# A change to a kernel

A Trainium2 kernel in raw Bass. Each change is traced through the code before it is run; then its result is given, and at the end why.

## The inputs

From the reference program:

~~~python
kernel_name = 'mk_decoder_preln_d2_seqx_r4_7f8960'
~~~

The reference program's inputs, by name, type and shape:

~~~text
x: float32 [16, 512, 256]
ctx_1024: float32 [16, 64, 256]
fside_BxSxS2_0: float32 [16, 512, 64]
mask_BxSxS2_bf1: bool [16, 512, 64]
mask_BxSxS2_ik1: int32 [16, 512, 64]
L0_attn_norm_w: float32 [256]
L0_attn_A_w: float32 [256, 256]
L0_attn_A_b: float32 [256]
L0_attn_B_w: float32 [256, 256]
L0_attn_C_w: float32 [256, 256]
L0_attn_D_w: float32 [256, 256]
L0_attn_out_w: float32 [256, 256]
L0_attn_out_b: float32 [256]
L0_xattn_Wq: float32 [256, 256]
L0_xattn_bq: float32 [256]
L0_xattn_Wk: float32 [256, 256]
L0_xattn_bk: float32 [256]
L0_xattn_Wv: float32 [256, 256]
L0_xattn_bv: float32 [256]
L0_xattn_Wo: float32 [256, 256]
L0_xattn_bo: float32 [256]
L0_ffn_W: float32 [256, 256]
L0_ffn_b: float32 [256]
L0_ffn_V_r: float32 [256, 32]
L0_ffn_C: float32 [256, 32]
L1_attn_W_ih: float32 [80, 256]
L1_attn_W_hh: float32 [80, 20]
L1_attn_b_ih: float32 [80]
L1_attn_b_hh: float32 [80]
L1_attn_W_mu: float32 [3, 20]
L1_attn_b_mu: float32 [3]
L1_attn_W_sig: float32 [1, 20]
L1_attn_b_sig: float32 [1]
L1_xattn_wq_k: float32 [256, 256]
L1_xattn_wq_b: float32 [256]
L1_xattn_wk_k: float32 [256, 256]
L1_xattn_wk_b: float32 [256]
L1_xattn_wv_k: float32 [256, 256]
L1_xattn_wv_b: float32 [256]
L1_xattn_wo_k: float32 [256, 256]
L1_xattn_wo_b: float32 [256]
L1_ffn_w_router: float32 [8, 256]
L1_ffn_w_fc: float32 [8, 128, 256]
L1_ffn_w_proj: float32 [8, 256, 128]
~~~

## The kernel

This version passes the check below. Parts that the changes do not touch are left out, as marked.

~~~python
from contextlib import ExitStack
import concourse.bass as bass
from concourse import mybir
ALU = mybir.AluOpType
ACT = mybir.ActivationFunctionType
F32 = mybir.dt.float32
BF16 = mybir.dt.bfloat16
I32 = mybir.dt.int32
AX_X = mybir.AxisListType.X
P = 128
B, S, D = 16, 512, 256
SK, H = 64, 16
GB = 4
NC_, NG = S // P, B // GB
NT = GB * P
# ... lines 16 to 19 left out
NE = 8
STEPS = P // NG
EPS = 1e-5
FMAX = 3.3895313892515355e38
VW = 2 * HD + 2
# ... lines 25 to 36 stand in the diff
    if stage < 2:
        return 0, stage, 2 * r + lane, 2 * stage + r, 2 * stage + r
    if stage == NC_ + 1:
        n = 3 * NG * lane + r
        return 1, NC_ - 1, 2 * r + 1 - lane, n, LAYER0_UNITS[lane] + n
    if lane == 0:
        return 0, stage, r, NG * (stage - 1) + r, NG * (stage - 1) + r
# ... lines 44 to 51 stand in the diff
    def __init__(self, lane, sb, sem):
        name, self.first = f"ln{lane}", LAYER0_UNITS[lane]
        self.stats, self.mv = sb(f"{name}_stats", [P, GB, 6]), sb(f"{name}_mv", [P, GB, 2])
# ... lines 55 to 61 left out
    def before(self, layer, n, k):
        return 4 * n + k if layer == 0 else 4 * self.first + 2 * n + k - 4
    def before_small(self, layer, n, k):
        return 26 * n + (0, 11, 16, 21)[k] if layer == 0 else 26 * self.first + 10 * n + 5 * (k - 4)
    def before_roots(self, layer, n, k):
        return 5 * n + (0, 2, 3, 4)[k] if layer == 0 else 5 * self.first + 3 * n + k - 4
# ... lines 68 to 76 left out
class Position:
    def __init__(self, lane, sb, sem):
        name = f"pos{lane}"
        self.x3_load, self.x5_store = sem(f"{name}_x3_load"), sem(f"{name}_x5_store")
# ... lines 81 to 108 left out
def norm_steps(k, after, rms=False):
# ... lines 110 to 118 left out
def attention_steps(l, k, one_bank=True):
# ... lines 120 to 146 left out
    before = [[], [], [], [("tanh", 0)], [("u", 0)], [("tanh", 1)], [("tanh", 2)], [("tanh", 3)]]
# ... lines 148 to 158 left out
    steps += norm_steps(2, [("add", 0), ("add", 1)])
# ... lines 160 to 166 left out
def row_steps():
    steps = [("pe", "rows", i, 1.3, []) for i in range(NG)]
    steps += [("dve", "rows", 5, 1.0, [("rows", 3)]), ("act", "rows", 4, 0.25, [("rows", 5)]), ("pe", "rows", 6, 0.4, [("rows", 4)]),
              ("act", "rows", 7, 0.3, [("rows", 6)]), ("dve", "rows", 8, 0.45, [("rows", 7)]), ("pe", "rows", 9, 0.3, [("rows", 8)]),
              ("dve", "rows", 10, 0.6, [("rows", 9), ("rows", 4)])]
    return steps
def layer1_steps(c, rows, one_bank, behind=None):
    steps = row_steps() if rows else []
    steps += [("sp", "loadx3", 0, 0.1, [])]
    part = 0.26 + 0.085 * (c + 1)
    for b in range(GB):
        steps += [("act", "square", b, part, [("rows", 10)]), ("act", "weight", b, part, [("square", b)])]
# ... lines 179 to 187 left out
    steps += [("dve", "size", 0, 0.15, [("squares", GB - 1)]), ("pool", "root", 8, 1.0, [("size", 0)])]
    steps += [("dve", "x4", h, 0.95, [("root", 8), ("ctx", c)]) for h in range(2)]
    steps += [("sp", "history", 9, 0.1, [("ctx", c)])]
    steps += norm_steps(4, [("x4", 0), ("x4", 1)]) + attention_steps(1, 4, one_bank)
    steps += [("sp", "loadc", 0, 0.1, [("gate", 7), ("pv", 7)])]
    steps += norm_steps(5, [("add", 0), ("add", 1)])
    steps += [("sp", "store", 0, 0.1, [("norm", 11)])]
    steps += [("pe", "router", 0, 2.4, [("land", 11)] + ([(behind, "slot", 0)] if behind is not None else [])), ("dve", "router", 1, 0.4, [("router", 0)]),
# ... lines 196 to 215 stand in the diff
            ("dve", "mleaky", k, 0.3, [("mrelu", k)]),
            ("act", "msquare", k, 0.3, [("mleaky", k), ("mexpert", k - 2)]),
            ("pe", "mexpert", k, 0.5, [("msquare", k), ("madd", k - 1)]),
            ("dve", "madd", k, 0.42, [("mexpert", k), ("mscatter", k - OUT_SLOTS)]),
            ("pool", "mscatter", k, 1.3, [("madd", k)])]
    return steps
def lstm_steps(count):
    steps = [("pool", "slots", k, 0.55, [("gates", 8 * k - 13)]) for k in range(count // 8)]
    for s in range(count):
        steps += [("pe", "gates", s, 0.34, [("state", s - 1), ("slots", s // 8)]), ("act", "tanh", s, 0.23, [("gates", s)]),
                  ("dve", "cell", s, 0.5, [("tanh", s)]), ("act", "tcell", s, 0.15, [("cell", s)]),
                  ("dve", "state", s, 0.4 if s % 8 < 7 else 0.75, [("tcell", s)])]
    return steps
# ... lines 229 to 236 stand in the diff
def planned_at(stage, rows, spread, window):
    recurrence, lead = P // bodies(stage), PACE[stage][0]
    streams = {0: layer0_steps() if stage < NC_ else [], 2: lstm_steps(recurrence) if 1 <= stage <= NC_ else []}
    if stage < 2:
        streams[1] = layer0_steps()
    elif stage <= NC_:
        streams[1] = layer1_steps(stage - 2, rows, False)
    elif stage == NC_ + 1:
# ... lines 245 to 251 stand in the diff
            needs = [(stream, x[0], 2 * x[1] + 1 if x[0] in HALVED else x[1]) if len(x) == 2 else x for x in needs if x[-1] >= 0]
            halves = 2 if family in HALVED else 1
            for index in range(halves * index, halves * index + halves):
                key = (stream, family, index)
# ... lines 256 to 259 left out
    for key, (engine, takes, needs) in list(steps.items()):
        if key[1] in ("square",) and (1, "rows", 10) in steps:
            needs = [x for x in needs if x[1] != "rows"] + [(1, "rows", 10)]
        elif key[1] == "square":
            needs = [x for x in needs if x[1] != "rows"]
# ... lines 265 to 275 left out
    while waiting:
        best = None
        for key in waiting:
# ... lines 279 to 281 left out
            ready = max([end[x] + (HOPS[steps[x][0]] if steps[x][0] != engine else 0.1) for x in needs], default=0.0)
            rank = remaining(key) + lead * key[0]
            if key[0] == 2:
# ... lines 285 to 291 stand in the diff
                best = offer
        key = best[3]
        engine, takes, _ = steps[key]
# ... lines 295 to 297 left out
        if engine not in ("dma", "clock"):
            order.append((engine, *key))
    kept, last = [], 0.0
    for who, *key in order:
        key = tuple(key)
        if who == "pe":
            gap = start[key] - last
            if gap > IDLE and stage in WARM and (stage <= NC_ or not rows or last > end[1, "wturn", 0]):
                kept += [("pe", 3, "warm", i) for i in range(int(gap * FILL / 0.22))]
# ... lines 307 to 309 left out
PLANS = {(stage, rows): planned(stage, rows) for stage in range(NC_ + 3) for rows in (False, True)
         if 2 <= stage < NC_ + 2 or not rows}
def positions(lane, c, n):
    return sum(range(1, c + 1)) * NG + (c + 1) * (n - NG * c) if lane else NC_ * n
def histories(lane, i, c, n):
# ... lines 315 to 317 left out
    return (sum(k // 2 + 1 for k in range(c)) * NG + even * (n - NG * c), sum((k + 1) // 2 for k in range(c)) * NG + odd * (n - NG * c))[i % 2]
def unit_number(lane, c, g, n):
    return NG * c + g if c == NC_ - 1 else n
# ... lines 321 to 324 left out
def run_stages(engine, name, step, lstm_step, expert_step, totals):
    def body(stage, r, rows=False):
        for who, stream, family, index in PLANS[stage, rows]:
            if who == name and stream == 2:
                c, per_body = stage - 1, P // bodies(stage)
                lstm_step(family, index, c, per_body * r, P * c + per_body * r, P * c // 8 + per_body // 8 * r)
# ... lines 331 to 339 stand in the diff
    for stage in range(2):
        body(stage, 0)
        with engine.Fori(1, bodies(stage)) as r:
            body(stage, r)
    for stage in range(2, NC_ + 2):
        if stage >= NC_:
            totals(stage - NC_)
        body(stage, 0, rows=True)
        if stage <= NC_:
# ... lines 349 to 356 stand in the diff
    with ctx:
        def sb(name, shape, dt=F32):
            return ctx.enter_context(nc.sbuf_tensor(name, shape, dt))
# ... lines 360 to 363 left out
        x3_dram = nc.dram_tensor("x3_dram", [B, S, D], F32, kind="Internal").ap()
        xln_dram = nc.dram_tensor("xln_dram", [B, S, D], F32, kind="Internal").ap()
        k_dram = nc.dram_tensor("k_dram", [2, P, NH, B, SK], F32, kind="Internal").ap()
        v_dram = nc.dram_tensor("v_dram", [2, B, P, NP * VW], F32, kind="Internal").ap()
        id_dram = nc.dram_tensor("id_dram", [ID_ROWS, 2], I32, kind="Internal").ap()
        x5_dram = nc.dram_tensor("x5_dram", [NC_, B, P, 2 * D], F32, kind="Internal").ap()
        ident = sb("ident", [P, P])
# ... lines 371 to 373 left out
        rank = sb("rank", [P, NE])
        neghalf = sb("neghalf", [P, GB])
        ones_row = sb("ones_row", [1, NE])
# ... lines 377 to 383 stand in the diff
        below = sb("below", [P, P])
        wA = sb("wA", [P, NH, D])
# ... lines 386 to 406 left out
        R = sb("R", [P, B, 3 * P])
# ... lines 408 to 439 left out
        xw = [whole(w) for w in (wA, wB, wC, wD, wOut, wF, wQ[0], wO[0])]
        parts = lambda w: [w[:, i:i + 2 * D] for i in range(0, 4 * D, 2 * D)]
        xw += parts(xin[0].rearrange("p b d -> p (b d)"))
        xg = tD + [sb(f"xg{i}", [P, 2 * D])[:, :] for i in range(2, TILE_SLOTS)]
        xid = [sb(f"xid{i}", [P, 2], I32) for i in range(TILE_SLOTS)]
        xgT = [sb(f"xgT{i}", [P, D]) for i in range(2)]
        xh = [sb(f"xh{i}", [P, P]) for i in range(2)]
        xq = [sb(f"xq{i}", [P, P]) for i in range(2)]
        xy = [sb(f"xy{i}", [P, D]) for i in range(OUT_SLOTS)]
        ctxA = xln[1][:, :, :, :].rearrange("p i b d -> p (i b d)").rearrange("p (h b k) -> p h b k", h=NH, b=B)
        kv_w = [(tiles[l].xres[:, 0:NH, :], tiles[l].xres[:, NH:2 * NH, :]) for l in range(2)]
        once = tiles[0].xnat
        nobody = tiles[1].xnat[:, :, :].rearrange("p b d -> p (b d)")[:, 0:ID_ROWS // P].bitcast(I32)
        tok32 = tiles[1].xnat[:, 3, 0:2 * NC_ * B].rearrange("p (c b k) -> p c b k", c=NC_, b=B)
# ... lines 454 to 456 left out
        KT = [tiles[l].scratch[:, 0:NH * B * SK].rearrange("p (h b k) -> p h b k", h=NH, b=B) for l in range(2)]
        p0 = ps("p0", [P, 3 * NT])
        p1 = ps("p1", [P, 4 * NT])
        pg = ps("pg", [P, NT])
        cell, ukept, tcell = (pg[0:B, j * P:j * P + PE_] for j in range(1, 4))
# ... lines 462 to 464 left out
        banks = [[p0[:, j * NT:(j + 1) * NT] for j in range(3)], [p1[:, j * NT:(j + 1) * NT] for j in range(4)]]
        t_bank = [pb, qb]
        px = qc
        one_bank = lambda l, layer, c: l == 0 or (layer == 1 and c == NC_ - 1)
        o_of = lambda l, layer, c: t_bank[l] if one_bank(l, layer, c) else px
# ... lines 470 to 478 stand in the diff
            sem(n) for n in ("w_load", "prep_in", "prep_pe", "prep_ev", "prep_v", "prep_done"))
        k_store = sem("k_store")
        v_store = [sem(f"v_store{i}") for i in range(GB)]
        scans = [Scan(lane, sem) for lane in range(2)]
        po = [Position(lane, sb, sem) for lane in range(2)]
        l_in, l_pe, l_tanh, l_u, l_c, l_tc, l_h, l_t, l_out = (
            sem(n) for n in ("l_in", "l_pe", "l_tanh", "l_u", "l_c", "l_tc", "l_h", "l_t", "l_out"))
        z_pe, z_exp, z_land, z_small = (sem(n) for n in ("z_pe", "z_exp", "z_land", "z_small"))
        r_pe, r_small, r_exp, r_oh, rank_pe, rank_small, counts_done = (
            sem(n) for n in ("r_pe", "r_small", "r_exp", "r_oh", "rank_pe", "rank_small", "counts_done"))
        ids_store = sem("ids_store")
        table_small = sem("table_small")
        m_in, m_rows = ([sem(f"{n}{i}") for i in range(TILE_SLOTS // 2)] for n in ("m_in", "m_rows"))
        m_take, m_turned, m_landed, m_hidden, m_leaked, m_acted, m_expert, m_added, m_give = (
            sem(n) for n in ("m_take", "m_turned", "m_landed", "m_hidden", "m_leaked", "m_acted", "m_expert", "m_added", "m_give"))
        o_store = [sem(f"o_store{i}") for i in range(OUT_SLOTS)]
# ... lines 495 to 497 left out
        loads = [
            (ident[:, :], a["c_ident"]), (tri[:, :], a["c_tri"]), (headmask[:, :], a["c_headmask"]),
            (rank[:, :], a["c_rank"]), (posl, a["c_posl"]),
# ... lines 501 to 530 left out
        def _(sp):
# ... lines 532 to 547 left out
            for i in range(GB):
                sp.wait_ge(v_store[i], 16 * (2 * B // GB))
# ... lines 550 to 573 left out
            def load_history(lane, i, c, g, n):
# ... lines 575 to 581 left out
                if positive(used):
                    sp.wait_ge(po[lane].context, used)
                sp.dma_start(xln[lane][:, i % 2, :, :], unit(xln_dram, i, g)).then_inc(po[lane].history[i % 2], 16)
            def sp_step(lane, layer, family, index, c, g, n, m):
# ... lines 586 to 592 left out
                elif family == "store":
                    sp.wait_ge(ln[lane].normed_act, ln[lane].before(1, n, 5) + 1)
                    sp.wait_ge(ln[lane].normed_dve, ln[lane].before(1, n, 5) + 1)
                    sp.dma_start(x5_dram[c, bass.ds(GB * g, GB), :, 0:D].rearrange("b t d -> t b d"), tiles[lane].xres[:, :, :]).then_inc(po[lane].x5_store, 16)
                    sp.dma_start(x5_dram[c, bass.ds(GB * g, GB), :, D:2 * D].rearrange("b t d -> t b d"), tiles[lane].xnat[:, :, :]).then_inc(po[lane].x5_store, 16)
                elif family == "loadx3":
                    if positive(n):
                        sp.wait_ge(po[lane].x5_store, 32 * n)
                    for k in range(2):
                        sp.wait_ge(scans[k].x3_store, 16 * (LAYER0_UNITS[k] if k else chunks_done(k, c)))
                    sp.dma_start(tiles[lane].xres[:, :, :], unit(x3_dram, c, g)).then_inc(po[lane].x3_load, 16)
                elif family == "history" and index < NC_:
                    load_history(lane, index, c, g, n)
# ... lines 606 to 617 left out
            def load_experts(first):
                for q in (first, first + 1):
                    s = q % TILE_SLOTS
                    if q >= TILE_SLOTS:
                        sp.wait_ge(m_expert, q - TILE_SLOTS + 1)
                        sp.wait_ge(o_store[(q - TILE_SLOTS) % OUT_SLOTS], 16 * ((q - TILE_SLOTS) // OUT_SLOTS + 1))
                    j = q - max(x for x in FIRST_TILE if x <= q)
                    which = sp.value_load(tile_i[0:1, 0, j:j + 1], min_val=0, max_val=NE - 1)
                    start = sp.value_load(tile_i[0:1, 1, j:j + 1], min_val=0, max_val=ID_ROWS - P)
                    sp.dma_start(xid[s][:, :], id_dram[bass.ds(start, P), :]).then_inc(m_in[s // 2], 16)
                    sp.dma_start(xw[s][:, 0:D].rearrange("p (h n) -> p h n", h=NH), halves(a["w_fc"])[:, :, bass.ds(which * P, P)]
# ... lines 629 to 645 stand in the diff
            for i in range(OUT_SLOTS):
                sp.wait_ge(o_store[i], 16 * ((FIRST_TILE[-1] - i + OUT_SLOTS - 1) // OUT_SLOTS))
        @block.tensor
        def _(pe):
            pe.wait_ge(w_load, NLOAD)
            for h in range(NH):
                pe.matmul(banks[0][0][:, h * D:(h + 1) * D], once[0:32, 3, h * P:(h + 1) * P], once[0:32, 2, :],
                              start=True, stop=True)
            pe.matmul(banks[0][1], tri[0:1, :], posl[0:1, :, :].rearrange("p c t -> p (c t)"), start=True, stop=True)
            pe.transpose(banks[0][2][:, 0:P], tri[:, :], ident[:, :]).then_inc(prep_pe, 1)
            n = 0
            for l in range(2):
                for m in range(NH):
                    for j in range(2):
                        if n >= 2:
                            pe.wait_ge(prep_ev, n - 1)
                        for k in range(NH):
                            i = pe.matmul(banks[1][n % 2], kv_w[l][0][:, k, m * P:(m + 1) * P],
# ... lines 664 to 748 left out
            def pe_lstm(family, s, c, time, k, pieces):
# ... lines 750 to 752 left out
                pe.matmul(pg[0:B, 0:80], slots[:, s % STEPS, :], wcat[:, :], start=True, stop=True).then_inc(l_pe, 1)
            def pe_step(lane, layer, family, i_, c, g, n, m):
# ... lines 755 to 798 left out
                elif family == "rows" and i_ < NG:
                    if i_ == 0:
                        pe.wait_ge(l_out, 4 * NG * (c + 1))
                        pe.wait_ge(at[1].o, 2 * GB * (LAYER0_UNITS[1] + NG * c))
                        if c:
                            pe.wait_ge(z_small, 7 * c)
                        if c >= 2:
                            pe.wait_ge(table_small, 11 * (c - 2) + 1)
# ... lines 807 to 810 left out
                elif family == "rows" and i_ == 6:
                    pe.wait_ge(z_small, 7 * c + 3)
                    pe.wait_ge(z_exp, c + 1)
                    pe.transpose(decay_t, decay[:, :], ident[:, :])
                    pe.transpose(drive_t, drive[:, 0, :], ident[:, :]).then_inc(z_pe, 1)
                elif family == "rows":
                    pe.wait_ge(z_small, 7 * c + 4)
                    pe.transpose(mu_p, muT[c % 2][:, :], ident[0:B, 0:B]).then_inc(z_pe, 1)
                elif family == "wturn":
                    if i_ == 0:
                        pe.wait_ge(rank_small, 5 * settled_before(lane, c, g, n))
                        if lane == 0 and g == 1:
                            pe.wait_ge(m_added, FIRST_TILE[1])
                    else:
                        pe.wait_ge(po[lane].landed, positions(lane, c, n) + i_)
                    if i_ == c:
                        pe.wait_ge(po[lane].masked, n + 1)
                    elif i_ == 0:
                        pe.wait_ge(po[lane].acted, 12 * n + 8)
                    for b in range(GB):
                        i = pe.transpose(t_bank[lane][:, b * P:(b + 1) * P], wexp[lane][:, b * (c + 1) * P + i_ * P:b * (c + 1) * P + (i_ + 1) * P], ident[:, :])
                    i.then_inc(po[lane].turned, 1)
                elif family == "ctx":
                    pe.wait_ge(po[lane].landed, positions(lane, c, n) + i_ + 1)
                    pe.wait_ge(po[lane].history[i_ % 2], 16 * (histories(lane, i_, c, n) + i_ // 2 + 1))
# ... lines 836 to 838 left out
                    i.then_inc(po[lane].context, 1)
# ... lines 840 to 846 left out
                elif family == "rank":
                    q = unit_number(lane, c, g, n)
# ... lines 849 to 855 stand in the diff
                    pe.matmul(ranks, every[:, :], wide(counts[:, :]), start=False, stop=False, skip_group_check=True)
                    for b in range(GB - 1):
                        pe.matmul(ranks[:, b + 1:GB, :], every[:, :], chosen[:, b:b + 1, :].broadcast_to([P, GB - 1 - b, NE]),
                                  start=False, stop=False, skip_group_check=True)
# ... lines 860 to 868 stand in the diff
                    pe.wait_ge(m_take, q + 1)
# ... lines 870 to 893 stand in the diff
            act.wait_ge(w_load, NLOAD)
            n = 0
            for l in range(2):
                for m in range(NH):
                    for j in range(2):
                        act.wait_ge(prep_pe, n + 2)
                        act.activation(KT[l][:, m, 8 * j:8 * j + 8, :].rearrange("p b k -> p (b k)"),
                                       banks[1][n % 2], ACT.Identity,
# ... lines 902 to 904 left out
            def act_lstm(family, s, c, time, k, pieces):
                if family == "tanh":
                    act.wait_ge(l_pe, k + s + 1)
                    act.activation(gates[:, 0:80], pg[0:B, 0:80], ACT.Tanh).then_inc(l_tanh, 1)
# ... lines 909 to 911 left out
            def act_step(lane, layer, family, i_, c, g, n, m):
# ... lines 913 to 936 left out
                elif family == "land":
# ... lines 938 to 940 left out
                    act.activation(w.xT[:, h, :], banks[lane][h], ACT.Identity).then_inc(ln[lane].landed, 1)
                elif family == "oland":
                    if i_ == 0:
                        act.wait_ge(t.turns, 6 * m + 4)
                    act.activation(w.xT[:, i_, :], banks[lane][i_], ACT.Identity).then_inc(t.lands, 1)
# ... lines 946 to 961 left out
                elif family == "pland":
# ... lines 963 to 965 left out
                    act.activation(w.exT[:, i_ % 2, :, :], t_bank[lane].rearrange("p (a t) -> p a t", a=4),
                                   ACT.Identity).then_inc(t.exT, 1)
# ... lines 968 to 985 left out
                elif family == "rows" and i_ == 4:
                    act.wait_ge(z_small, 7 * c + 3)
                    act.activation(spread[:, 0, :], z_rows[:, :, 3], ACT.Exp, scale=-1.0).then_inc(z_exp, 1)
                elif family == "rows":
                    act.wait_ge(z_pe, 3 * c + 2)
                    act.activation(decayT[:, :], decay_t, ACT.Identity).then_inc(z_land, 1)
                elif family == "square":
                    p = po[lane]
                    if i_ == 0:
                        act.wait_ge(z_small, 7 * c + 7)
# ... lines 996 to 1005 left out
                elif family == "squares":
                    p = po[lane]
                    width = (c + 1) * P
                    if i_ == 0:
                        act.wait_ge(p.masked, n + 1)
                        if positive(n):
                            act.wait_ge(p.x5_store, 32 * n)
# ... lines 1013 to 1018 left out
                elif family == "wland":
                    p = po[lane]
# ... lines 1021 to 1023 left out
                    elif i_ >= 2:
                        act.wait_ge(p.context, positions(lane, c, n) + i_ - 1)
                    act.activation(wT[lane][i_ % 2], t_bank[lane], ACT.Identity).then_inc(p.landed, 1)
# ... lines 1027 to 1041 stand in the diff
                        act.wait_ge(m_expert, q - 1)
                    act.activation(xq[k % 2][:, :], xh[k % 2][:, :], ACT.Square, scale=0.5).then_inc(m_acted, 1)
            run_stages(act, "act", act_step, act_lstm, act_expert, lambda phase: None)
        @block.vector
        def _(dve):
# ... lines 1047 to 1052 left out
            dve.memset(every[:, :], 1.0)
            dve.memset(counts[:, :], 0.0)
            dve.memset(nobody, T)
            dve.memset(warm[:, :], 1.0)
            dve.memset(carry[:, :, :], 0.0)
            for t in xg[2:]:
# ... lines 1059 to 1069 left out
            dve.wait_ge(w_load, NLOAD)
            for w in (wA, wB, wC, wD):
                for h in range(NH):
# ... lines 1073 to 1079 stand in the diff
            dve.tensor_copy(same[:, :], ident[:, :])
            dve.tensor_scalar(biasA[:, :], biasA[:, :], 0.5, None, ALU.mult)
            dve.tensor_scalar(biasQ[0][:, :], biasQ[0][:, :], -0.25, None, ALU.mult)
# ... lines 1083 to 1088 left out
            dve.tensor_tensor(wF[:, :, :], banks[0][0][:, 0:NH * D].rearrange("p (h n) -> p h n", h=NH), wF[:, :, :],
# ... lines 1090 to 1098 left out
            dve.tensor_copy(irow[:, :], banks[0][1])
            dve.tensor_copy(below[:, :], banks[0][2][:, 0:P])
            dve.tensor_scalar(tok32[:, 0, 0, :], before_p.broadcast_to([P, 2]), -1.0, float(P), ALU.mult, ALU.add).then_inc(prep_in, 1)
            made = 7
            for axis, size in ((0, NC_), (1, B)):
# ... lines 1104 to 1129 left out
            dve.wait_ge(prep_v, 4 * B)
# ... lines 1131 to 1156 left out
            def add_product(l, h, done):
                x = tiles[l].xres[:, 2 * h:2 * h + 2, :]
                dve.tensor_tensor(x, banks[l][h].rearrange("p (b d) -> p b d", b=2), x, ALU.add).then_inc(done, 1)
            def attention_step(l, layer, family, i_, c, n, m):
# ... lines 1161 to 1170 left out
                elif family == "max":
# ... lines 1172 to 1174 left out
                    dve.tensor_reduce(w.mx[:, u % 4, :], banks[l][j].rearrange("p (a k) -> p a k", a=NE), AX_X, ALU.min).then_inc(t.top, 1)
# ... lines 1176 to 1199 left out
            def dve_step(lane, layer, family, i_, c, g, n, m):
# ... lines 1201 to 1203 left out
                elif family == "stat":
# ... lines 1205 to 1210 left out
                    else:
                        if k in (1, 3):
                            dve.wait_ge(l0.x_ready, 4 * n + k + h)
                        elif k == 4:
                            dve.wait_ge(po[lane].x4, 3 * n + h + 2)
# ... lines 1216 to 1246 left out
                elif family == "u":
                    dve.wait_ge(l0.p_ready, 8 * n + 4 * i_ + 2)
                    dve.wait_ge(l0.t_act, 6 * n + 3 * i_ + 1)
                    dve.scalar_tensor_tensor(
                        sU[lane][:, GB * i_:GB * i_ + GB, 1:P + 1], tD[lane].rearrange("p (b t) -> p b t", b=GB), 1.0,
                        banks[lane][1 + i_].rearrange("p (b t) -> p b t", b=GB), ALU.add, ALU.mult).then_inc(l0.u_ready, 1)
# ... lines 1253 to 1299 left out
                elif family == "router":
# ... lines 1301 to 1310 left out
                    dve.scalar_tensor_tensor(lg[:, 2, :, :], lg[:, 1, :, :], 1.0,
                                             rank[:, :].rearrange("p (o e) -> p o e", o=1).broadcast_to([P, GB, NE]),
                                             ALU.is_ge, ALU.mult).then_inc(r_small, 1)
                    dve.wait_ge(r_small, 4 * q + 3)
                    dve.tensor_reduce(lmx[:, 1, :], lg[:, 2, :, :], AX_X, ALU.max).then_inc(r_small, 1)
                    dve.wait_ge(r_small, 4 * q + 4)
# ... lines 1317 to 1323 stand in the diff
                                      ALU.mult).then_inc(rank_small, 1)
                    dve.tensor_reduce(added[:, :], chosen[:, :, :].rearrange("p b e -> p e b"), AX_X, ALU.add).then_inc(rank_small, 1)
                    dve.tensor_copy(tok[:, :, :], tok_all[:, c, bass.ds(GB * g, GB), :]).then_inc(rank_small, 1)
                    dve.wait_ge(rank_small, 5 * q + 2)
                    dve.tensor_reduce(slot_f[:, :], place[:, :, :], AX_X, ALU.add).then_inc(rank_small, 1)
                    dve.tensor_tensor(counts[:, :], counts[:, :], added[:, :], ALU.add).then_inc(counts_done, 1)
                    dve.wait_ge(rank_small, 5 * q + 4)
                    dve.tensor_copy(slot_i[:, :], slot_f[:, :]).then_inc(rank_small, 1)
# ... lines 1332 to 1339 stand in the diff
                                  steps_row[:, 1:2, 0:rooms].broadcast_to([1, NE, rooms]), ALU.is_gt).then_inc(table_small, 1)
                dve.wait_ge(table_small, 11 * phase + 1)
                dve.tensor_reduce(counted[:, 0, :], over, AX_X, ALU.add).then_inc(table_small, 1)
                dve.wait_ge(table_small, 11 * phase + 2)
                dve.tensor_tensor_scan(counted[:, 1, :], ones_row[:, :], counted[:, 0, :], 0.0, ALU.mult, ALU.add).then_inc(table_small, 1)
                dve.tensor_scalar(counted[:, 2, :], counted[:, 0, :], -1.0, float(rooms), ALU.mult, ALU.add).then_inc(table_small, 1)
                dve.wait_ge(table_small, 11 * phase + 4)
                past = mark[:, 0, 0:count * NE].rearrange("p (j e) -> p j e", e=NE)
                skip = mark[:, 1, 0:count * NE].rearrange("p (j e) -> p j e", e=NE)
                by_expert = lambda i: counted[:, i:i + 1, :].broadcast_to([1, count, NE])
                number = steps_row[:, 0, 0:count]
                dve.tensor_tensor(past, number.rearrange("p (j o) -> p j o", o=1).broadcast_to([1, count, NE]), by_expert(1),
                                  ALU.is_ge).then_inc(table_small, 1)
                dve.wait_ge(table_small, 11 * phase + 5)
                dve.tensor_reduce(tile_f[:, 0, 0:count], past, AX_X, ALU.add).then_inc(table_small, 1)
                dve.tensor_tensor(skip, past, by_expert(2), ALU.mult).then_inc(table_small, 1)
                dve.wait_ge(table_small, 11 * phase + 7)
                dve.tensor_reduce(tile_f[:, 1, 0:count], skip, AX_X, ALU.add).then_inc(table_small, 1)
                if phase:
                    pair = FIRST_TILE[phase] // 2 - 1
                    dve.wait_ge(m_in[pair % (TILE_SLOTS // 2)], 96 * (pair // (TILE_SLOTS // 2) + 1))
                dve.tensor_scalar(tile_i[:, 0, 0:count], tile_f[:, 0, 0:count], float(NE - 1), None, ALU.min)
                dve.wait_ge(table_small, 11 * phase + 8)
                dve.tensor_tensor(tile_f[:, 1, 0:count], tile_f[:, 1, 0:count], number, ALU.add).then_inc(table_small, 1)
                dve.wait_ge(table_small, 11 * phase + 9)
                dve.tensor_scalar(tile_i[:, 1, 0:count], tile_f[:, 1, 0:count], float(BASE[phase]), float(P), ALU.add,
# ... lines 1366 to 1382 stand in the diff
                    dve.wait_ge(z_pe, 3 * c + 1)
                    dve.tensor_scalar(decay[:, :], z_rows[:, :, 0], 0.0, None, ALU.max).then_inc(z_small, 1)
                    dve.tensor_scalar(drive[:, 1, :], z_rows[:, :, 1], 0.0, 1.0 / S, ALU.max, ALU.mult)
                    dve.tensor_scalar(drive[:, 0, :], z_rows[:, :, 2], 0.0, tcol[:, 0, c:c + 1], ALU.max, ALU.mult).then_inc(z_small, 1)
                    dve.wait_ge(z_small, done + 2)
                    dve.tensor_tensor(drive[:, 0, :], drive[:, 0, :], drive[:, 1, :], ALU.add).then_inc(z_small, 1)
                elif part == 8:
                    dve.wait_ge(z_land, c + 1)
                    carried = muT[(c + 1) % 2][:, P - 1:P] if c else 0.0
                    dve.tensor_tensor_scan(muT[c % 2][:, :], decayT[:, :], drive_t, carried, ALU.mult, ALU.add).then_inc(z_small, 1)
                else:
                    dve.wait_ge(z_exp, c + 1)
                    dve.tensor_scalar(spread[:, 1, :], spread[:, 0, :], 1.0, 0.5 ** 0.5, ALU.add, ALU.mult).then_inc(z_small, 1)
                    dve.wait_ge(z_small, done + 5)
                    dve.wait_ge(z_pe, 3 * c + 3)
                    if c:
                        dve.wait_ge(po[1].acted, 12 * NG * c)
                    dve.scalar_tensor_tensor(posb[:, :], mu_p, -1.0, spread[:, 1, :], ALU.mult, ALU.mult).then_inc(z_small, 1)
                    dve.tensor_scalar(posa[:, :], spread[:, 1, :], tcol[:, 1, c:c + 1], None, ALU.mult).then_inc(z_small, 1)
# ... lines 1402 to 1426 left out
        def _(pool):
# ... lines 1428 to 1443 left out
            def pool_step(lane, layer, family, i_, c, g, n, m):
# ... lines 1445 to 1447 left out
                if family == "root":
                    if i_ == 8:
                        pool.wait_ge(po[lane].x4, 3 * n + 1)
                        pool.tensor_tensor(po[lane].nrm[:, 1, :], po[lane].nrm[:, 0, :], neghalf[:, :], ALU.pow).then_inc(po[lane].root, 1)
# ... lines 1452 to 1482 left out
                elif family == "ids":
# ... lines 1484 to 1488 left out
                    for b in range(GB):
                        pool.indirect_dma_start(id_dram, bass.IndirectOffsetOnAxis(ap=slot_i[:, b:b + 1], axis=0), tok[:, b, :],
                                                None).then_inc(ids_store, 16)
                elif family == "mask":
                    p = po[lane]
                    pool.wait_ge(p.acted, 12 * n + 8)
                    last = wexp[lane][:, 0:GB * (c + 1) * P].rearrange("p (b i) -> p b i", b=GB)[:, :, c * P:(c + 1) * P]
                    pool.tensor_tensor(last, last, below[:, :].rearrange("p (o t) -> p o t", o=1).broadcast_to([P, GB, P]),
# ... lines 1497 to 1503 stand in the diff
                    if positive(q - TILE_SLOTS + 1):
# ... lines 1505 to 1511 stand in the diff
                    pool.wait_ge(m_added, q + 1)
                    pool.tensor_tensor(held[:, 1 + TILE_SLOTS + k % OUT_SLOTS:2 + TILE_SLOTS + k % OUT_SLOTS], neghalf[0:1, 0:1], neghalf[0:1, 1:2], ALU.mult).then_inc(m_give, 1)
                    pool.indirect_dma_start(rows6, bass.IndirectOffsetOnAxis(ap=xid[s][:, 1:2], axis=0), xy[k % OUT_SLOTS][:, :], None,
                                            bounds_check=T - 1, oob_is_err=False).then_inc(o_store[k % OUT_SLOTS], 16)
            run_stages(pool, "pool", pool_step, pool_lstm, pool_expert, lambda phase: None)
# ... lines 1517 to 1576 left out
~~~

## The check

Each version is built for the chip and then run in the instruction-level simulator with its race detector on. The run must end, and the outputs must be finite and agree with the reference within bounds. A version can fail by a data race, a semaphore race, a deadlock, NaN or inf, wrong values, a read of memory that it has not written, or a refusal by the build. The simulator fills memory that was never written with NaN and refuses most reads of bytes that still belong to an earlier tile.

## Change 1, to the kernel above

~~~diff
--- before.py
+++ after.py
@@ -25,12 +25,13 @@
 LAYER0_UNITS = (12, 4)
 T = NC_ * B * P
 TILE_SLOTS, OUT_SLOTS = 10, 5
-TILES = (40, 24, 24)
-FIRST_TILE = (0, 40, 64, 88)
-SETTLED = (2, 3, NC_)
-ROOM = (32, 16, 16)
-BASE = (0, 304, 464)
-ID_ROWS = 78848
+TILES = (40, 24, 16, 16)
+FIRST_TILE = (0, 40, 64, 80, 96)
+SETTLED = (2 * NG, 3 * NG, 3 * NG + 2, NC_ * NG)
+STORED = (2 * B * P, 3 * B * P, (3 * B + B // 2) * P, T)
+ROOM = (32, 16, 8, 8)
+BASE = (0, 304, 464, 544)
+ID_ROWS = 79872
 def bodies(stage):
     return NG // 2 if stage < 2 or stage > NC_ else NG
 def lane_unit(lane, stage, r):
@@ -44,8 +45,11 @@
     return 1, stage - 2, r, NG * (stage - 2) + r, NG * (stage - 2) + LAYER0_UNITS[1] + r
 def chunks_done(lane, c):
     return 2 * min(c + 1, 2) + (NG * max(c - 1, 0) if lane == 0 else 0)
-def phase_of(c):
-    return max(c - 1, 0)
+def phase_of(q, c):
+    return max(c - 1, 0) if c < NC_ - 1 else 2 + (q >= SETTLED[2])
+def tiles_in(stage, r):
+    phase = 0 if stage == NC_ else 3 if stage > NC_ + 1 else 1 + r
+    return phase, TILES[phase] // (NG if phase == 0 else 1)
 LANES = [[lane_unit(lane, stage, r) for stage in range(NC_ + 2) if lane or stage != NC_ for r in range(bodies(stage))]
          for lane in range(2)]
 class LayerNorm:
@@ -196,20 +200,18 @@
               ("act", "router", 2, 0.15, [("router", 1)]), ("dve", "router", 3, 0.5, [("router", 2)]),
               ("pe", "rank", 0, 0.4, [("router", 3)]), ("dve", "slot", 0, 1.4, [("rank", 0)]), ("pool", "ids", 0, 4.0, [("slot", 0)])]
     return steps
-def bodies_of_tiles(stage):
-    return bodies(stage) if stage <= NC_ + 1 else 1
-def expert_steps(count, every, one_bank):
+def expert_steps(count, every, one_bank, lag):
     steps = []
     for p in range(count // 2):
         steps += [
-            ("clock", "due", p, 2 * every, [("due", p - 1)]),
-            ("sp", "mload", p, 5.6, [("due", p - 1), ("mexpert", 2 * p + 1 - TILE_SLOTS), ("mscatter", 2 * p + 1 - TILE_SLOTS)]),
+            ("clock", "due", p, 2 * every if p else lag, [("due", p - 1)]),
+            ("sp", "mload", p, 5.6, [("due", p), ("mexpert", 2 * p + 1 - TILE_SLOTS), ("mscatter", 2 * p + 1 - TILE_SLOTS)]),
             ("dma", "mids", p, 0.1, [("mload", p)])]
         steps += [("pool", "mgather", k, 1.3, [("mids", p), ("madd", k - TILE_SLOTS)]) for k in (2 * p, 2 * p + 1)]
         steps += [("dma", "mrows", p, 0.1, [("mgather", 2 * p + 1)])]
     for k in range(count):
         steps += [
-            ("pe", "mturn", k, 0.45, [("mrows", k // 2), ("madd" if one_bank else "mland", k - 1)]),
+            ("pe", "mturn", k, 0.45, [("mrows", k // 2), ("mleaky" if one_bank else "mland", k - 1)]),
             ("act", "mland", k, 0.38, [("mturn", k), ("mhidden", k - 2)]),
             ("pe", "mhidden", k, 0.5, [("mland", k), ("mleaky", k - 1)]),
             ("act", "mrelu", k, 0.28, [("mhidden", k), ("msquare", k - 1)]),
@@ -229,8 +231,9 @@
 HOPS = {"pe": 0.15, "act": 0.08, "dve": 0.08, "pool": 0.1, "sp": 0.2, "dma": 7.0, "clock": 0.0}
 PACE = {0: (4.0, 0.4), 1: (16.0, 0.6), 2: (4.0, 0.3), 3: (0.0, 0.4), 4: (-18.0, 0.35), 5: (22.0, 0.4), 6: (0.0, 0.4)}
 HALVED = ("product", "query", "out", "proj", "ffn", "gated", "base")
-TILE_EVERY = {4: 8.5, 5: 9.0, 6: 0.5}
-IDLE, FILL, WARM = 0.3, 0.9, (0, 1, 2, 3, 4, 5, 6)
+TILE_EVERY = (8.5, 4.5, 6.5, 0.5)
+TILE_LAG = (0.5, 3.0, 8.0, 0.1)
+IDLE, FILL, WARM = 0.3, 0.9, (0, 1, 2, 3, 4, 6)
 def planned(stage, rows):
     spreads = range(72, 152, 8) if 1 <= stage <= NC_ else (0,)
     return min((planned_at(stage, rows, spread, window) for spread in spreads for window in (0.2, PACE[stage][1])), key=lambda plan: plan[0])[1]
@@ -245,7 +248,8 @@
         streams[1] = layer1_steps(NC_ - 1, rows, True)
         streams[0] = layer1_steps(NC_ - 1, False, True, behind=1)
     if stage >= NC_:
-        streams[3] = expert_steps(TILES[stage - NC_] // bodies_of_tiles(stage), TILE_EVERY[stage], stage == NC_ + 1)
+        phase, count = tiles_in(stage, 0 if rows else 1)
+        streams[3] = expert_steps(count, TILE_EVERY[phase], stage == NC_ + 1, TILE_LAG[phase])
     steps, after, last = {}, {}, {}
     for stream, found in streams.items():
         for engine, family, index, takes, needs in found:
@@ -285,7 +289,7 @@
                 ready = max(ready, spread * key[2] / recurrence) if key[1] == "gates" else ready
                 rank += 1000.0
             elif key[0] == 3:
-                rank -= 1000.0
+                rank -= 60.0
             begin = max(ready, free.get(engine, 0.0))
             offer = (round(begin / window), -rank, begin, key)
             if best is None or offer < best:
@@ -331,9 +335,8 @@
             elif who == name and family == "warm":
                 step(0, stage, family, index, 0, 0, 0, 0)
             elif who == name and stream == 3:
-                size = TILES[stage - NC_] // bodies_of_tiles(stage)
-                expert_step(family, stage, FIRST_TILE[stage - NC_] + size * r + index,
-                            (FIRST_TILE[stage - NC_] + (size * r if stage > NC_ else 0) + index), r)
+                phase, count = tiles_in(stage, r)
+                expert_step(family, phase, FIRST_TILE[phase] + (count * r if phase == 0 else 0) + index, FIRST_TILE[phase] + index, r)
             elif who == name:
                 layer, c, g, n, m = lane_unit(stream, stage, r)
                 step(stream, layer, family, index, c, g, n, m)
@@ -349,8 +352,9 @@
             with engine.Fori(1, NG) as r:
                 body(stage, r)
         else:
+            totals(2)
             body(stage, 1)
-    totals(2)
+    totals(3)
     body(NC_ + 2, 0)
 def decoder_program(nc, a, out):
     ctx = ExitStack()
@@ -377,7 +381,7 @@
         held = sb("held", [1, 1 + TILE_SLOTS + OUT_SLOTS])
         before = sb("before", [P, P], BF16)
         every = sb("every", [P, P], BF16)
-        first = [sb(f"first{i}", [P, NE], BF16) for i in range(3)]
+        first = [sb(f"first{i}", [P, NE], BF16) for i in range(4)]
         counts = sb("counts", [P, NE], BF16)
         irow = sb("irow", [P, S])
         tcol = sb("tcol", [P, 2, NC_])
@@ -470,9 +474,9 @@
         z_rows = px[:, 0:4 * B].rearrange("p (b j) -> p b j", j=4)
         decay_t, drive_t, mu_p = px[0:B, 64:64 + P], px[0:B, 192:192 + P], px[:, 320:320 + B]
         total_row = px[:, 400:400 + NE]
-        x_turn = lambda stage: pg[:, 0:D] if stage == NC_ + 1 else banks[0][0][:, 0:D]
-        x_hidden = lambda stage: pg[:, 0:P] if stage == NC_ + 1 else banks[0][1][:, 0:P]
-        x_out = lambda stage: pg[:, D:2 * D] if stage == NC_ + 1 else banks[0][2][:, 0:D]
+        x_turn = lambda phase: pg[:, 0:D] if phase in (1, 2) else banks[0][0][:, 0:D]
+        x_hidden = lambda phase: pg[:, 0:P] if phase in (1, 2) else banks[0][1][:, 0:P]
+        x_out = lambda phase: px[:, D:2 * D] if phase in (1, 2) else banks[0][2][:, 0:D]
         ln = [LayerNorm(lane, sb, sem) for lane in range(2)]
         at = [Attention(f"at{i}", sem) for i in range(2)]
         w_load, prep_in, prep_pe, prep_ev, prep_v, prep_done = (
@@ -629,17 +633,18 @@
                                  ).then_inc(m_in[s // 2], 16)
                     sp.dma_start(xw[s][:, D:2 * D], a["w_proj"][:, bass.ds(which, 1), :].rearrange("p o n -> p (o n)")).then_inc(m_in[s // 2], 16)
             for stage in range(NC_ + 3):
-                if stage >= NC_:
-                    phase = stage - NC_
-                    sp.wait_ge(table_small, 11 * (phase + 1))
-                    sp.wait_ge(ids_store, 16 * GB * NG * SETTLED[phase])
-                    sp.wait_ge(po[1].x5_store, 32 * min(NG * SETTLED[phase], 14))
-                    if phase == 2:
-                        sp.wait_ge(po[0].x5_store, 64)
                 for r in range(bodies(stage) if stage < NC_ + 2 else 1):
                     for who, lane, family, index in PLANS[stage, 2 <= stage < NC_ + 2 and r == 0]:
                         if who == "sp" and lane == 3:
-                            load_experts(FIRST_TILE[stage - NC_] + TILES[stage - NC_] // bodies_of_tiles(stage) * r + 2 * index)
+                            phase, count = tiles_in(stage, r)
+                            first_tile = FIRST_TILE[phase] + (count * r if phase == 0 else 0) + 2 * index
+                            if first_tile == FIRST_TILE[phase]:
+                                sp.wait_ge(table_small, 11 * (phase + 1))
+                                sp.wait_ge(ids_store, 16 * GB * SETTLED[phase])
+                                sp.wait_ge(po[1].x5_store, 32 * (8, 12, 13, 14)[phase])
+                                if phase >= 2:
+                                    sp.wait_ge(po[0].x5_store, 32 * (phase - 1))
+                            load_experts(first_tile)
                         elif who == "sp":
                             layer, c, g, n, m = lane_unit(lane, stage, r)
                             sp_step(lane, layer, family, index, c, g, n, m)
@@ -849,7 +854,7 @@
                     pe.wait_ge(r_oh, q + 1)
                     if positive(q):
                         pe.wait_ge(counts_done, q)
-                    phase = phase_of(c)
+                    phase = phase_of(q, c)
                     ranks = t_bank[lane][:, 64:64 + GB * NE].rearrange("p (b e) -> p b e", b=GB)
                     wide = lambda v: v.rearrange("p (o e) -> p o e", o=1).broadcast_to([P, GB, NE])
                     pe.matmul(ranks, before[:, :], chosen[:, :, :], start=True, stop=False, skip_group_check=True)
@@ -860,9 +865,11 @@
                     pe.matmul(ranks, every[:, :], wide(first[phase][:, :]), start=False, stop=True,
                               skip_group_check=True).then_inc(rank_pe, 1)
             def pe_totals(phase):
-                pe.wait_ge(counts_done, NG * SETTLED[phase] + phase)
+                pe.wait_ge(counts_done, SETTLED[phase] + phase)
                 pe.matmul(total_row, every[:, :], counts[:, :], start=True, stop=True).then_inc(rank_pe, 1)
-            def pe_expert(family, stage, q, k, r):
+                if phase == 2:
+                    pe.wait_ge(table_small, 11 * phase + 1)
+            def pe_expert(family, phase, q, k, r):
                 s = k % TILE_SLOTS
                 turns = q // TILE_SLOTS if isinstance(q, int) else r
                 if family == "mturn":
@@ -870,24 +877,26 @@
                     pe.wait_ge(m_rows[s // 2], 32 * turns + 32)
                     if positive(q):
                         pe.wait_ge(m_landed, q)
-                    if stage == NC_ + 1:
-                        pe.wait_ge(m_added, q)
+                    if phase in (1, 2):
+                        pe.wait_ge(m_leaked, q)
+                        if q == FIRST_TILE[1]:
+                            pe.wait_ge(z_small, 7 * NC_)
                     for h in range(NH):
-                        i = pe.transpose(x_turn(stage)[:, h * P:(h + 1) * P], xg[s][:, D + h * P:D + (h + 1) * P], ident[:, :])
+                        i = pe.transpose(x_turn(phase)[:, h * P:(h + 1) * P], xg[s][:, D + h * P:D + (h + 1) * P], ident[:, :])
                     i.then_inc(m_turned, 1)
                 elif family == "mhidden":
                     pe.wait_ge(m_landed, q + 1)
                     if positive(q):
                         pe.wait_ge(m_leaked, q)
                     for h in range(NH):
-                        i = pe.matmul(x_hidden(stage), xw[s][:, h * P:(h + 1) * P], xgT[k % 2][:, h * P:(h + 1) * P],
+                        i = pe.matmul(x_hidden(phase), xw[s][:, h * P:(h + 1) * P], xgT[k % 2][:, h * P:(h + 1) * P],
                                       start=(h == 0), stop=(h == NH - 1))
                     i.then_inc(m_hidden, 1)
                 else:
                     pe.wait_ge(m_acted, 2 * q + 2)
                     if positive(q):
                         pe.wait_ge(m_added, q)
-                    pe.matmul(x_out(stage), xq[k % 2][:, :], xw[s][:, D:2 * D], start=True, stop=True).then_inc(m_expert, 1)
+                    pe.matmul(x_out(phase), xq[k % 2][:, :], xw[s][:, D:2 * D], start=True, stop=True).then_inc(m_expert, 1)
             run_stages(pe, "pe", pe_step, pe_lstm, pe_expert, pe_totals)
         @block.scalar
         def _(act):
@@ -1027,15 +1036,15 @@
                 elif family == "router":
                     act.wait_ge(r_small, 4 * unit_number(lane, c, g, n) + 2)
                     act.activation(lg[:, 1, :, :], lg[:, 0, :, :], ACT.Exp).then_inc(r_exp, 1)
-            def act_expert(family, stage, q, k, r):
+            def act_expert(family, phase, q, k, r):
                 if family == "mland":
                     act.wait_ge(m_turned, q + 1)
                     if positive(q - 1):
                         act.wait_ge(m_hidden, q - 1)
-                    act.activation(xgT[k % 2][:, :], x_turn(stage), ACT.Identity).then_inc(m_landed, 1)
+                    act.activation(xgT[k % 2][:, :], x_turn(phase), ACT.Identity).then_inc(m_landed, 1)
                 elif family == "mrelu":
                     act.wait_ge(m_hidden, q + 1)
-                    act.activation(xh[k % 2][:, :], x_hidden(stage), ACT.Relu).then_inc(m_acted, 1)
+                    act.activation(xh[k % 2][:, :], x_hidden(phase), ACT.Relu).then_inc(m_acted, 1)
                 else:
                     act.wait_ge(m_leaked, q + 1)
                     if positive(q - 1):
@@ -1073,7 +1082,7 @@
                     dve.tensor_scalar(w[:, h, :], w[:, h, :], normw[:, h:h + 1], None, ALU.mult)
             dve.tensor_scalar(wOut[:, :, :], wOut[:, :, :], 0.25, None, ALU.mult)
             dve.tensor_tensor(before[:, :], tri[:, :], ident[:, :], ALU.subtract)
-            for i in range(3):
+            for i in range(4):
                 dve.tensor_scalar(first[i][:, :], rank[:, :], -float(ROOM[i]), float(BASE[i] + NE * ROOM[i]), ALU.mult, ALU.add)
             for i in range(2):
                 dve.tensor_scalar(steps_row[:, i, :], jrow[:, 0, 0:64], float(S * (1, P)[i]), -float((1, P)[i]), ALU.mult, ALU.add)
@@ -1317,7 +1326,7 @@
                     dve.tensor_tensor(chosen[:, :, :], lg[:, 2, :, :], bc(lmx[:, 1, :]), ALU.is_equal).then_inc(r_oh, 1)
                 elif family == "slot":
                     q = unit_number(lane, c, g, n)
-                    dve.wait_ge(rank_pe, q + 1 + phase_of(c))
+                    dve.wait_ge(rank_pe, q + 1 + phase_of(q, c))
                     if positive(q):
                         dve.wait_ge(ids_store, 16 * GB * q)
                     dve.tensor_tensor(place[:, :, :], t_bank[lane][:, 64:64 + GB * NE].rearrange("p (b e) -> p b e", b=GB), chosen[:, :, :],
@@ -1332,8 +1341,8 @@
             def dve_totals(phase):
                 rooms, count = ROOM[phase], TILES[phase]
                 wide = lambda v, x, y: v.rearrange("p (x y) -> p x y", x=x)
-                dve.wait_ge(rank_pe, NG * SETTLED[phase] + phase + 1)
-                if phase < 2:
+                dve.wait_ge(rank_pe, SETTLED[phase] + phase + 1)
+                if phase < 3:
                     dve.memset(counts[:, :], 0.0).then_inc(counts_done, 1)
                 over = mark[:, 0, 0:NE * rooms].rearrange("p (e m) -> p e m", e=NE)
                 dve.tensor_tensor(over, total_row[0:1, :].rearrange("p (e o) -> p e o", o=1).broadcast_to([1, NE, rooms]),
@@ -1366,17 +1375,17 @@
                                   ALU.mult).then_inc(table_small, 1)
                 dve.wait_ge(table_small, 11 * phase + 10)
                 dve.memset(counted[:, 1, 0:1], 0.0).then_inc(table_small, 1)
-            def dve_expert(family, stage, q, k, r):
+            def dve_expert(family, phase, q, k, r):
                 written = q // OUT_SLOTS if isinstance(q, int) else 2 * r + k // OUT_SLOTS
                 if family == "mleaky":
                     dve.wait_ge(m_acted, 2 * q + 1)
-                    dve.tensor_tensor(xh[k % 2][:, :], x_hidden(stage), xh[k % 2][:, :], ALU.add).then_inc(m_leaked, 1)
+                    dve.tensor_tensor(xh[k % 2][:, :], x_hidden(phase), xh[k % 2][:, :], ALU.add).then_inc(m_leaked, 1)
                     return
                 dve.wait_ge(m_expert, q + 1)
                 if positive(q - OUT_SLOTS + 1):
                     dve.wait_ge(m_give, q - OUT_SLOTS + 1)
                     dve.wait_ge(o_store[k % OUT_SLOTS], 16 * written)
-                dve.tensor_tensor(xy[k % OUT_SLOTS][:, :], x_out(stage), xg[k % TILE_SLOTS][:, 0:D], ALU.add).then_inc(m_added, 1)
+                dve.tensor_tensor(xy[k % OUT_SLOTS][:, :], x_out(phase), xg[k % TILE_SLOTS][:, 0:D], ALU.add).then_inc(m_added, 1)
             def position_rows(part, c):
                 done = 7 * c
                 if part == 5:
@@ -1497,7 +1506,7 @@
                                        ALU.mult).then_inc(p.masked, 1)
             rows5 = x5_dram.rearrange("c b t d -> (c b t) d")
             rows6 = out.rearrange("b s d -> (b s) d")
-            def pool_expert(family, stage, q, k, r):
+            def pool_expert(family, phase, q, k, r):
                 s = k % TILE_SLOTS
                 turns = q // TILE_SLOTS if isinstance(q, int) else r
                 if family == "mgather":
@@ -1505,7 +1514,7 @@
                         pool.wait_ge(m_added, q - TILE_SLOTS + 1)
                     pool.wait_ge(m_in[s // 2], 96 * turns + 96)
                     pool.tensor_tensor(held[:, 1 + s:2 + s], neghalf[0:1, 0:1], neghalf[0:1, 1:2], ALU.mult).then_inc(m_take, 1)
-                    stored = SETTLED[stage - NC_] * B * P
+                    stored = STORED[phase]
                     pool.indirect_dma_start(xg[s][:, :], None, rows5[0:stored], bass.IndirectOffsetOnAxis(ap=xid[s][:, 0:1], axis=0),
                                             bounds_check=stored - 1, oob_is_err=False).then_inc(m_rows[s // 2], 16)
                 else:
~~~

### Trace

1. Hunks in order.
- Constants: tiles become (40,24,16,16) with FIRST_TILE ending at 96. `SETTLED` counts units, and `STORED`, `ROOM`, `BASE` and `ID_ROWS` get a fourth phase.
- `phase_of(q, c)` and the new `tiles_in`.
- `expert_steps`: a lag, `due` shifted, and `mturn` planned after `mleaky`.
- Pace: per-phase `TILE_EVERY` and `TILE_LAG`, 5 dropped from `WARM`, priority −60.
- `run_stages`: `totals(2)` between the two bodies of stage 5, `totals(3)` before stage 6.
- `first` has four tiles.
- PSUM: `x_out` moves from `pg` to `px[:, D:2 * D]` in phases 1 and 2.
- SP: the phase waits move to the first load of each phase.
- PE: `pe_totals` waits on `table_small`; `mturn` waits on `m_leaked` and once on `z_small`.
- ACT, DVE and Pool take a phase argument; the memset bound becomes 3; the gather uses `STORED`.

2. Units. B=16, so NG=4, NC_=4 and T=8192. SETTLED = (8,12,14,16). Stage 5 body 0 runs lane 1 g=0 (q=12) and lane 0 g=1 (q=13); body 1 runs q=14 and 15. `totals(2)` therefore follows 14 units and `totals(3)` follows 16. STORED = 4096, 6144, 7168, 8192; units 12 and 13 cover batches 0..7 of c=3, ending at (48+8)*128=7168. Body 1 stores begin at row 7168, outside the phase 2 gather. Closed.

3. Are tile counts sufficient? 4096 tokens need at most 32+8=40 tiles, 2048 need 24, and 1024 need 16. Stage 4 takes 10 per body; stage 5 takes 24 and then 16; stage 6 takes 16. `tiles_in(stage, 0 if rows else 1)` gives phase 1 for the rows plan and phase 2 for the other, matching bodies 0 and 1. Stage 6 gives phase 3 for any r. Every first tile is even, so slot pairs stay aligned.

4. Id regions. A dead tile starts at j + 8*rooms − total. For phase 2 the furthest is 15+64−8=71, so 464+71=535 < 544. For phase 3, 544+71=615 < 624 = 79872/128. `nobody` is 624 columns wide, below `tok32` at column 768. `first` in bf16: 464+8e reaches 520 and 544+8e reaches at most 600. These are multiples of 8, exact where the bf16 spacing is 2 or 4. Closed. The fourth `first` tile adds 16 bytes per partition and is filled by `range(4)`.

5. Semaphore sums.
- `rank_pe` for q=12: 12 ranks + 2 totals + 1 = 15 = q+1+2. For q=14: 14+3+1 = 18 = q+1+3.
- `counts_done` at `pe_totals(2)`: 14 units + 2 memsets = 16 = 14+2. At phase 3: 16+3=19, which needs the memset of phase 2, and `phase < 3` supplies it.
- `dve_totals` increments `table_small` 11 times, so SP waits 11, 22, 33, 44.
- `ids_store` is 64 per unit, equal to 16*GB*SETTLED.
- `po[1].x5_store` reaches 32*13 after body 0 and `po[0]` reaches 32; phase 3 wants 14 and 2. All match.

6. Does rank(12) see the memset of `counts`? The wait is only `counts_done >= 12`, but `r_oh >= 13` comes from DVE after the memset in `dve_totals(1)`. The Trainium skill says the VectorE queue is strict FIFO. rank(14) is covered likewise by `r_oh` 15 after the phase 2 memset. For q=13, `behind=1` plans the lane 0 router after slot 12, so its one-hot follows that counts update.

7. Deadlock at the new SP point? In body 1, SP holds at tile 64 for table 33 and `ids_store` 896. Both come from work whose loads SP issued in body 0 or earlier. `dve_totals(2)` waits pair 31, `m_in[1] >= 96*7`; pairs 1,6,...,31 are seven loads, all in body 0. Phase 3 waits pair 39, `m_in[4] >= 96*8`, also issued. `pe_totals(2)` issues its matmul before waiting for 23, and DVE's `over` needs `rank_pe` 17 from that matmul. No cycle.

8. In stage 5 `pg` now holds only `x_turn` and `x_hidden`, which overlap in columns 0..127. Both engines' reads end before the next PE write. The mexpert of the previous tile no longer touches that bank.

9. `px` columns 256..511 overlap `drive_t`, `mu_p` and `total_row`. At q=40 PE waits `z_small >= 28`. DVE makes seven increments per c, the sixth being the `mu_p` read, so the rows are finished. Could PE wait before issuing rows 9? The plan puts the first gather behind lag 3.0, load 5.6 and two 7.0 hops, over 22 µs, while the row chain is around 10 µs. That order looks safe. Layer 1 at c=3 uses `t_bank` through `one_bank`, not `px`.

10. `total_row` against `x_out`. totals(1) is read before tile 40, because SP waits table 22 first. After totals(2) PE waits for 23, the `over` read, before tile 64 writes. The opposite direction: can totals(2) write `px` while DVE reads tile 63? The `m_added` wait of mexpert(63) is only for 63, and `pe_totals(2)` waits only `counts_done >= 16`. That increment is slot(13) on DVE. If madd(63) precedes slot(13) in the DVE plan, FIFO order closes it; otherwise it is a race. The same holds for tile 79 and slot(15).

11. Tile timing: pair 11 is due at 3+11*9=102 µs and its rows arrive near 124. In phase 2 pair 7 is due at 8+7*13=99, with rows near 121. The slot time depends on attention step costs in lines left out, so the order cannot be computed. Slot(13) is the tail of the lane 0 chain, behind lane 1's slot, with two fp32 units and 24 tiles sharing PE. It is plausibly later than the last add, but this is not proven.

12. Ends: final `o_store[0]` wants 16*20, and 96 tiles put 20 in slot 0; slot 1 wants 19. Dropping 5 from `WARM` removes filler matmuls from stage 5; their target bank is in lines left out. Phase 3 uses lane 0's banks after `ids_store` for all 16 units, so rank and slot have finished with them.

13. Weighing: counts, regions, gathers and `pg` reuse close. The riskiest access is the `total_row` matmul over tile 63's `x_out`. It is closed only by the DVE order of madd before the slot step's `counts_done` increment, and a race is the main alternative. The forecast is a pass with moderate confidence.

Verdict before the run: it passes the check (chance of passing: 62 in 100).

### Result

The version failed with a data race.

~~~text
PsumBankConflict: PSUM bank conflict (core 0): DVE READ(p1) and the earlier PE WRITE(p1) both use PSUM bank 6, partitions 0-31, and nothing orders them: the earlier instruction is PE instruction #7914 and engine DVE is only synchronized with PE instructions through #7913.
Prior Instruction I-12764 :  PE Matmult wait:S[counts_done]>=19 out=[dt.float32@p1_set+1936:[[2048, 128], [1, 8]]] in=[dt.bfloat16@counts_set:[[8, 128], [1, 8]], dt.bfloat16@every_set:[[128, 128], [1, 128]]] start_tensor_calc=True stop_tensor_calc=True tile_size=(128, 128) tile_position=(0, 0)  update:S[rank_pe]++1
Current Instruction I-27475 : DVE TensorTensor wait:S[o_store4]>=240 out=[dt.float32@xy4_set:[[256, 128], [1, 256]]] in=[dt.float32@p1_set+1792:[[2048, 128], [1, 256]], dt.float32@xg9_set:[[512, 128], [1, 256]]] op=AluOpType.add  update:S[m_added]++1
~~~

## Trying a fix

Step 10 names it. `counts_done` 19 is `pe_totals(3)`; `o_store4` 240 with `xg9` is the add of tile 79. Slot 15 precedes that add, so `pe_totals` must itself wait for `m_added`: 80 there, likewise 64 at `totals(2)`, where tile 63 rests only on plan order.

~~~diff
--- before.py
+++ after.py
@@ -867,4 +867,6 @@
             def pe_totals(phase):
                 pe.wait_ge(counts_done, SETTLED[phase] + phase)
+                if phase >= 2:
+                    pe.wait_ge(m_added, FIRST_TILE[phase])
                 pe.matmul(total_row, every[:, :], counts[:, :], start=True, stop=True).then_inc(rank_pe, 1)
                 if phase == 2:
~~~

The new wait puts the `total_row` matmul after every add that reads `x_out` in `px`. Those adds stand in the DVE body before its totals, and the `mexpert` matmuls they need stand before the wait on PE, so no cycle forms. `m_added` cannot pass 64 or 80 until PE moves on. The remaining risk is a later fault in stage 6 or in the final waits that this race hid. Chance of passing: 86 in 100.

The patched version passed the check.

The run confirms that waits for 64 and 80 adds end the reported race and that no deadlock or later fault follows; the patched version was not run on a chip. The patch cures the fault. It gives up the overlap of the totals matmul with the last add of phases 1 and 2, and no part of the change. The failing run, which had no wait for 64, did not report tile 63 against totals(2), so the need of that wait is not proven.

## Why change 1 failed

The rule that decides is bank reuse. The PSUM page of the Trainium skill says that a TensorE write and a VectorE read on one bank and quadrant at once raise `PSUM_COLLISION`, and the data read can be wrong. Columns 400 to 407 also lie inside the product. A chip would be exposed to harm (not run). Before the change, `x_out` in stage 5 was in `pg`, away from `total_row`.

The trace in hindsight. Step 10 reached the place, but the fault was left conditional and then outweighed. Step 11 estimated when rows arrive but never a time for either slot step, and called the favourable order "plausibly later" for slot(13) only. The pair that failed, tile 79 with slot(15), got no argument of its own. Two smaller statements are false, though neither changes the result. Step 7 puts all seven loads of pairs 1, 6, ..., 31 in body 0, but pairs 1, 6, 11 and 16 are tiles of phase 0, loaded in stage 4; all seven are still issued before the wait. Step 9 puts the first gather behind two 7.0 hops, but only one stands before the gather; the second stands between it and the first `mturn`.

The printed code offered no ordering to lean on. `expert_steps` has no need that names a slot step, `("dve", "slot", 0, 1.4, [("rank", 0)])` names no `madd`, and the change sets `rank -= 60.0`. In the failing version no wait in `pe_totals` names `m_added`, and the wait of `mexpert` for tile 79 covers only 79 adds, through tile 78. Step 13 should have ranked this as the expected failure.

The second place named, tile 63 against totals(2), was not reported in the failing run. The patched version guards it too, with the wait for 64.

To carry over. When a change moves a matmul output into a PSUM bank and quadrant that another step also writes, require for each writer a wait that covers the last read of the other's data. The wait may also rest on queue order, as where it names a later compute instruction of the reading engine. If that queue order comes from a computed plan, work the plan out; until then, count the access as not shown to be ordered.
